# A change to a kernel

A Trainium2 kernel in raw Bass. Each change is traced through the code before it is run; then its result is given, and at the end why.

## The inputs

From the reference program:

~~~python
kernel_name = 'mk_xattn_ffn_d1_seqx_r4_b6be1d'
~~~

The reference program's inputs, by name, type and shape:

~~~text
x: float32 [8, 512, 256]
ctx_1024: float32 [8, 64, 256]
L0_xattn_Wq: float32 [256, 16, 64]
L0_xattn_bq: float32 [16, 64]
L0_xattn_Wk: float32 [256, 16, 64]
L0_xattn_bk: float32 [16, 64]
L0_xattn_Wv: float32 [256, 16, 64]
L0_xattn_bv: float32 [16, 64]
L0_xattn_Wo: float32 [16, 64, 256]
L0_xattn_bo: float32 [256]
L0_ffn_wq: float32 [256, 256]
L0_ffn_wk: float32 [256, 256]
L0_ffn_wv: float32 [256, 256]
L0_ffn_wo: float32 [256, 256]
L0_ffn_w1: float32 [256, 1024]
L0_ffn_w2: float32 [1024, 256]
L0_ffn_w3: float32 [256, 1024]
L0_ffn_attn_norm_w: float32 [256]
L0_ffn_ff_norm_w: float32 [256]
L0_ffn_moe_norm_w: float32 [256]
L0_ffn_router_w: float32 [256, 8]
L0_ffn_ew1: float32 [8, 256, 256]
L0_ffn_ew2: float32 [8, 256, 256]
L0_ffn_ew3: float32 [8, 256, 256]
~~~

## The kernel

This version passes the check below. Parts that the changes do not touch are left out, as marked.

~~~python
from contextlib import ExitStack
import concourse.bass as bass
from concourse import mybir
ALU = mybir.AluOpType
ACT = mybir.ActivationFunctionType
AX = mybir.AxisListType
F32 = mybir.dt.float32
F32R = mybir.dt.float32r
BF16 = mybir.dt.bfloat16
P = 128
B, S, D = 8, 512, 256
T = S // P
KD = D // P
CH, CHD, CK = 16, 64, 64
PAIRS = CH // 2
H, HD = 16, 16
NREP = 6
KREP = NREP * HD
MROWS = 3
G = H // 4
FF = 1024
FB = FF // P
E, EH = 8, 256
EB = EH // P
EPS = 1e-5
REG = S * B + P
MT = 2 * S * B // P + E
EW = (2 * KD + EB) * D
MASKED = -1e30
PBUF = 4
EW_EARLY = 6
Q_PART = (0, 0, 1, 1, 0, 2)
K_PART = (0, 1, 0, 1, 2, 0)
UNITS = 10
CHUNKS = 3
SHIFTS = ((0, 8), (8, 16))
PER = dict(
    x_in=16, kv_in=64, stats=4, stats1=1, mv1=1, rstd1=1, xn1=1, xT1=2, xnT=2, bq=1,
    m_ps=4, m_act=2, m_dve=2, bqk_ps=2, bqk_sb=2, vw_ps=4, vw_sb=4,
    sc_ps=4, sc_add=4, sc_sub=4, sc_exp=4, sc_rec=4, sc_nrm=4,
    pT_ps=8, pT_sb=8, pv_ps=4, xb=1, x1=4, mv2=4, rstd2=4, xn2=4, xT2=2, xn2T=2,
    qk_ps=4, part1=4, rest1=4, part2=4, part3=4, v_ps=4, v_sb=4, lg=4,
    q_out=96, k_out=96, rep_q=96, rep_k=96, z=1,
    gmax=1, gexp=1, mask=1, rank_ps=1, slot=1, slot_copy=1, scat=256, dve_step=41, pool_a=4, pool_n=1,
    a_ps=32, a_max=32, m_part=2, mT_ps=2, mT_sb=2, m_row0=48, m_row1=48,
    b_ps=G * UNITS, b_exp=G * UNITS, va_ps=G * CHUNKS, av_sb=4, avT_ps=4, o_rec=4, o_nrm=4,
    oT_ps=2, oT_sb=2, wo_ps=2, wo_sq=2, wo_ri=1, wo_n=2, hb=1, h=2, yb=1, hT_ps=2, hT_sb=2, hT_lo=2,
    fu_ps=16, fu_th=8, fu_u=8, fu_g=8, fd_ps=8, fd_sq=1, fd_ri=1, fd_n=1, y=1, y_out=16, pool_f=2,
)
AHEAD = dict(fd_n=1, fd_ps=1, y=1, y_out=16)
def scores_of(grp):
    order = [("sc", grp, u) for u in range(6)] + [("va", grp, 0)]
    order += [("sc", grp, u) for u in range(6, 9)] + [("va", grp, 1), ("sc", grp, 9)]
    return order
SCORES = []
# ... lines 56 to 62 left out
CROSS = [
# ... lines 64 to 70 left out
ON_PE = ("x_turn", "m", "bqk", "cs", "vw", "ct", "cv")
def interleaved():
    first, last = CROSS.index(("bqk", 0)), CROSS.index(("ct", 3, 1))
    slots = [i for i, s in enumerate(CROSS) if s[0] in ON_PE and first <= i <= last]
    order, given = [], 0
    for i, s in enumerate(CROSS):
        order.append(s)
        if i in slots:
            want = (slots.index(i) + 1) * len(SCORES) // len(slots)
            order += SCORES[given:want]
            given = want
    return order
STEPS = interleaved() + [
# ... lines 84 to 97 left out
OF_PREVIOUS = ("sc", "va", "out_t")
def of_previous(step):
    return step[0][0] == "f" or step[0] in OF_PREVIOUS or step == ("shift", 1)
def steps_of(attention, net, ahead=True):
    if attention:
        first = [] if net else [("x_stats",), ("x_apply",)]
        return first + [s for s in STEPS if (net or not of_previous(s)) and (ahead or s[0][:2] != "nx")]
    return [("shift", 1), ("f_hb",)] + SCORES + [("out_t", G - 1), ("f_o_turn",), ("f_wo",), ("f_wo_sq",), ("f_o_norm",), ("f_h_turn",), ("f_yb",)]
def ending():
    order = []
    for m in range(FB + 1):
        if m < FB:
            order += [("fu", m, 0), ("fu", m, 1), ("gate", m), ("mix", m), ("fg", m, 0), ("fg", m, 1)]
        if m:
            order += [("fd", m - 1, 0), ("fd", m - 1, 1), ("mix_sq", m - 1), ("mix_y", m - 1)]
    return order + [("f_end",), ("f_scale",)]
def up_banks(b, m):
    return ((0, 1) if b is None else (2, 3)) if m % 2 and (b is None or m < 3) else (4, 5)
def rep_at(h):
    return h % (H // KD) * KD + h // (H // KD)
def score_rows(u):
    if u < 4:
        return [(u, 0, 0)]
    if u < 8:
        return [(u - 4, 1, 0), (u - 4, 3, 384)]
    return [(2 * (u - 8), 2, 0), (2 * (u - 8) + 1, 2, 256)]
def prob_at(j, kb):
    return (j * 512, 2048 + j * 512, 4096 + j * 256, 2048 + j * 512 + 384)[kb]
def xattn_ffn(nc, A, out):
    per = PER
    counted = {}
    with ExitStack() as ctx:
        def sb(name, shape, dt=F32):
            return ctx.enter_context(nc.sbuf_tensor(name, shape, dt))
        def sem(name):
            return ctx.enter_context(nc.semaphore(name))
        freed = sem("freed")
        sems = {n: sem(n) for n in per}
        kv_out = [sem(f"p0_kv_out{i}") for i in range(4)]
        p0 = {n: sem("p0_" + n) for n in ("w_first", "bias_ps", "w_early", "w_mid", "w_late", "norms", "split_hi", "split", "ident", "const", "iota", "tr_ps", "tr_sb", "kv_ps", "kv_sb", "bk")}
        moe = {n: sem("moe_" + n) for n in ("table_step", "table", "ids_off", "ids", "ew_in", "zero", "xT_ps", "xT", "up_ps", "th", "u", "g", "gT_ps", "gT", "dn_ps", "eo")}
        xs_in = [sem(f"xs_in{i}") for i in range(4)]
        ids_in = [sem(f"ids_in{i}") for i in range(4)]
        eo_out = [sem(f"eo_out{i}") for i in range(4)]
        fin = {n: sem("fin_" + n) for n in ("gated", "mix", "sq", "eps", "ri", "scaled", "y", "y_in", "out")}
        got = [sem(f"got{i}") for i in range(PBUF)]
        wq = sb("wq", [P, KD, D])
        wk = sb("wk", [P, KD, D])
        wv = sb("wv", [P, KD, D + E])
# ... lines 147 to 172 left out
        pad_ids = sb("pad_ids", [P, E + 1], mybir.dt.uint32)
        ids_all = sb("ids_all", [P, 2 * B * T], mybir.dt.uint32)
        zeros = sb("zeros", [P, D])
        with nc.sbuf_tensor("hT", [P, 2, KD, S], F32R) as hT:
            pass
        room = sb("room", [P, 28672])
        def part(a, n):
            return room[:, a:a + n]
# ... lines 181 to 202 left out
        ctx_in = part(17408, 1024).rearrange("p (t n) -> p t n", t=4)
        ctxT = part(18432, 1024).rearrange("p (k n) -> p k n", k=KD)
        bias_in = part(19456 + 3 * 512, P)[0:3 * PAIRS, :]
        kv_st = part(19456, 2048).rearrange("p (i n) -> p i n", i=4)
        w13_in = [part(15360 + i * KD * FF, KD * FF).rearrange("p (k n) -> p k n", k=KD) for i in range(2)]
        ew = part(5120, E * EW)
        base2 = 5120 + E * EW
        xs = part(base2, 4 * D).rearrange("p (i n) -> p i n", i=4)
        xsT = part(base2 + 1024, 2 * D).rearrange("p (i n) -> p i n", i=2)
        e_th = part(base2 + 1536, 2 * D).rearrange("p (i n) -> p i n", i=2)
        e_uu = part(base2 + 2048, 2 * D).rearrange("p (i n) -> p i n", i=2)
        e_g = part(base2 + 2560, 2 * D).rearrange("p (i n) -> p i n", i=2)
        e_gT = part(base2 + 3072, 2 * D).rearrange("p (i n) -> p i n", i=2)
        eo = part(base2 + 3584, 4 * D).rearrange("p (i n) -> p i n", i=4)
        xin = sb("xin", [P, T, D])
        x1 = sb("x1", [P, T, D])
        xn = sb("xn", [P, T, D])
        yb = sb("yb", [P, T, D])
        hb = sb("hb", [P, T, D])
        xnT = sb("xnT", [P, KD, S])
        xn2T = sb("xn2T", [P, KD, S])
        o_tok = sb("o_tok", [P, T, D])
        parts = [xnT[:, :, :].rearrange("p k n -> p (k n)").bitcast(BF16).rearrange("p (a n) -> p a n", a=4),
# ... lines 226 to 243 left out
        small = sb("small", [P, 8, T, E])
        lg, g_a, g_b, g_c, mask1, mask2, mask, pos = (small[:, i, :, :] for i in range(8))
        g1 = sb("g1", [P, 8, T])
        maskb = sb("maskb", [P, T, E], BF16)
        ahead = sb("ahead", [P, T + 1, E])
        idx_f = sb("idx_f", [P, T, 2])
        idx_u = sb("idx_u", [P, T * 2], mybir.dt.uint32)
        ids_now = sb("ids_now", [P, T * 2], mybir.dt.uint32)
        ids_in_sb = sb("ids_in_sb", [P, 4], mybir.dt.uint32)
        ids_off = sb("ids_off", [P, 4], mybir.dt.uint32)
        ids_u = sb("ids_u", [P, 4], mybir.dt.uint32)
        spare_off = sb("spare_off", [P, MT], mybir.dt.uint32)
        gate_b = sb("gate_b", [P, T, 2])
        gate_all = sb("gate_all", [P, B * T * 2])
        nm = sb("nm", [P, T, H])
# ... lines 259 to 268 left out
        table = sb("table", [P, 2, MT], mybir.dt.uint32)
        zero_row = sb("zero_row", [P, E], mybir.dt.uint32)
        t_a = xn2T[:, :, :].rearrange("p k n -> p (k n)")[:, 512:512 + 4 * MT].rearrange("p (i j) -> p i j", i=4)
        begun = rest[:, :, :].rearrange("p i n -> p (i n)")[:, 0:MT * E].rearrange("p (j e) -> p j e", e=E)
        pair = part(5120, PBUF * 2 * T * D).rearrange("p (i t k d) -> p i t k d", i=PBUF, t=T, k=2)
        mixed = part(13312, PBUF * T * D).rearrange("p (i t d) -> p i t d", i=PBUF, t=T)
        squares_e = part(17408, PBUF * T * D).rearrange("p (i t d) -> p i t d", i=PBUF, t=T)
        y_home = [part(22016 + i * T * D, T * D).rearrange("p (t d) -> p t d", t=T) for i in range(B - 2)]
        y_home += [xnT[:, :, :].rearrange("p k n -> p (k n)").rearrange("p (t d) -> p t d", t=T)]
        ss_e = sb("ss_e", [P, PBUF, T])
        se_e = sb("se_e", [P, PBUF, T])
        ri_e = sb("ri_e", [P, PBUF, T])
        ps = ctx.enter_context(nc.psum_tensor("ps", [P, 8 * 512], F32))
        def bank(i, n=512, at=0):
            return ps[:, i * 512 + at:i * 512 + at + n]
        def internal(name, shape, dt=F32):
            return nc.dram_tensor(name, shape, dt, kind="Internal").ap()
        kt_d = internal("kt_d", (PAIRS, P, B * CK))
        vt_d = internal("vt_d", (PAIRS, P, B * CK))
        parts_d = internal("parts_d", (3, 2, P, KD, S), BF16)
        y_d = internal("y_d", (B, P, T, D))
        xs_d = internal("xs_d", (E * REG + P, D))
        ids_d = internal("ids_d", (E * REG + P, 1), mybir.dt.uint32)
        pair_d = internal("pair_d", (2 * B * S + (E + 1 + MT) * P, D))
        def done(ins, name, n=1):
            counted[name] = counted.get(name, 0) + n
            return ins.then_inc(sems[name], n)
        def need(eng, b, name, k):
            eng.wait_ge(sems[name], b * per[name] + k + AHEAD.get(name, 0))
        def before(eng, b, name):
            if not (isinstance(b, int) and b == 0):
                eng.wait_ge(sems[name], b * per[name] + AHEAD.get(name, 0))
        def carry_wait():
            nc.vector.memset(spare[:, :], 0.0)
        def in_batches(eng, walk, before_last=lambda: None):
            walk(0, None)
            for b in range(1, B):
                walk(b, b - 1)
            before_last()
            walk(None, B - 1)
        def walked(b, c, end=False):
            return ending() if end else steps_of(b is not None, c is not None, b != B - 1)
        def in_tiles(eng, walk, peeled=1):
            for q in range(peeled):
                walk(q, q == 0, False)
            with eng.Fori(peeled, MT // 4 - 1, 1) as q:
                walk(q, False, False)
            walk(MT // 4 - 1, False, True)
        x_v = A["x"].rearrange("b (t p) d -> b p t d", p=P)
        o_v = out.rearrange("b (t p) d -> b p t d", p=P)
        def at_batch(v, b):
            return v[b:b + 1, :, :, :].rearrange("a p t d -> p (a t) d") if isinstance(b, int) else v[bass.ds(b, 1), :, :, :].rearrange("a p t d -> p (a t) d")
        def span(b, n):
            return slice(b * n, (b + 1) * n) if isinstance(b, int) else bass.ds(b * n, n)
        block = ctx.enter_context(nc.Block())
        @block.sync
        def _(sp):
            def load_x(b):
                before(sp, b, "xb")
                before(sp, b, "xn1")
                done(sp.dma_start(xin[:, :, :], at_batch(x_v, b)), "x_in", 16)
            def load_kv(b):
                before(sp, b, "vw_ps")
                for dst, src in ((k_bd, kt_d), (v_bd, vt_d)):
                    for i in range(2):
                        half = slice(i * CHD, (i + 1) * CHD)
                        done(sp.dma_start(dst[half, :, i * CK:(i + 1) * CK],
                                          src.rearrange("a p n -> p a n")[half, :, span(b, CK)]), "kv_in", 16)
            def send_shifts(b, i):
                first_head, end_head = SHIFTS[i]
                need(sp, b, "mT_sb", i + 1)
                for r in range(MROWS):
                    done(sp.dma_start(q_rep[KREP + r:KREP + r + 1, rep_at(first_head):rep_at(end_head - 1) + 1:KD, :],
                                      mT[r * H + first_head:r * H + end_head, i, :]), f"m_row{i}", 16)
# ... lines 343 to 358 left out
            def load_late_weights():
                for dst, src in ((wq, "L0_ffn_wq"), (wk, "L0_ffn_wk")):
                    sp.dma_start(dst[:, :, :], A[src].rearrange("(k p) n -> p k n", p=P)).then_inc(p0["w_late"], 16)
                sp.dma_start(wv[:, :, 0:D], A["L0_ffn_wv"].rearrange("(k p) n -> p k n", p=P)).then_inc(p0["w_late"], 16)
                sp.dma_start(wv[:, :, D:D + E], A["L0_ffn_router_w"].rearrange("(k p) n -> p k n", p=P)).then_inc(p0["w_late"], 16)
                for dst, src in ((wo, "L0_ffn_wo"), (w13_in[0], "L0_ffn_w1"), (w13_in[1], "L0_ffn_w3"), (w2, "L0_ffn_w2")):
                    sp.dma_start(dst[:, :, :], A[src].rearrange("(k p) n -> p k n", p=P)).then_inc(p0["w_late"], 16)
                for dst, src in ((aw_bc, "L0_ffn_attn_norm_w"), (fw_bc, "L0_ffn_ff_norm_w"), (mw_bc, "L0_ffn_moe_norm_w")):
                    sp.dma_start(dst[:, :], A[src].partition_broadcast(P)).then_inc(p0["w_late"], 16)
            def tiles(q, is_first, is_last):
                for i in range(4):
                    row = sp.value_load(table[0:1, 1, span(q * 4 + i, 1)], min_val=0, max_val=E * REG)
                    if not is_first:
                        sp.wait_ge(moe["xT_ps"], q * 4 + i - 3)
                        sp.sem_inc(freed, 1)
                    sp.dma_start(xs[:, i, :], xs_d[bass.ds(row, P), :]).then_inc(xs_in[i], 16)
            def load_experts(experts):
                for e in experts:
                    up = ew[:, e * EW:e * EW + 2 * KD * D].rearrange("p (k i n) -> p k i n", k=KD, i=2)
                    down = ew[:, e * EW + 2 * KD * D:(e + 1) * EW].rearrange("p (m n) -> p m n", m=EB)
                    for dst, w in ((up[:, :, 0, :], "L0_ffn_ew1"), (up[:, :, 1, :], "L0_ffn_ew3"), (down, "L0_ffn_ew2")):
                        sp.dma_start(dst, A[w][e, :, :].rearrange("(k p) n -> p k n", p=P)).then_inc(moe["ew_in"], 16)
            def experts_first():
                sp.wait_ge(moe["table"], 2)
                for e in range(E):
                    row = sp.value_load(zero_row[0:1, e:e + 1], min_val=0, max_val=E * REG - P)
                    sp.dma_start(xs_d[bass.ds(row, P), :], zeros[:, :]).then_inc(moe["zero"], 16)
                    sp.dma_start(ids_d[bass.ds(row, P), :], pad_ids[:, e:e + 1]).then_inc(moe["zero"], 16)
                sp.dma_start(xs_d[E * REG:, :], zeros[:, :]).then_inc(moe["zero"], 16)
                sp.dma_start(ids_d[E * REG:, :], pad_ids[:, E:E + 1]).then_inc(moe["zero"], 16)
                sp.wait_ge(sems["va_ps"], B * per["va_ps"])
                sp.wait_ge(sems["b_ps"], B * per["b_ps"])
                load_experts(range(EW_EARLY, E))
                sp.wait_ge(moe["zero"], 16 * 2 * (E + 1))
                sp.wait_ge(sems["scat"], B * per["scat"])
                tiles(0, True, False)
            def batch(b, c, end=False):
                if c is not None:
                    send_shifts(c, 1)
                if b is not None:
                    if c is None:
                        load_late_weights()
                    for a in range(4):
                        for i, name in enumerate(("part1", "part2", "part3")):
                            need(sp, b, name, a + 1)
                            done(sp.dma_start(parts_d[i, a // 2, :, a % 2, :], parts[i][:, a, :]), ("q_out", "k_out")[a // 2], 16)
                    if c is not None:
                        need(sp, c, "b_ps", per["b_ps"])
                        sp.sem_inc(freed, 1)
                    need(sp, b, "k_out", per["k_out"])
                    for j in range(NREP):
                        src = parts_d[K_PART[j], 1, :, :, :].rearrange("(h d) a n -> d h (a n)", d=HD)
                        done(sp.dma_start(k_rep[j:KREP:NREP, :, :].rearrange("d (h a) n -> d h (a n)", a=KD), src), "rep_k", 16)
                    if not (isinstance(b, int) and b == B - 1):
                        load_kv(b + 1)
                        load_x(b + 1)
                    send_shifts(b, 0)
                    if b == B - 1:
                        need(sp, b, "pv_ps", per["pv_ps"])
                        need(sp, b, "q_out", per["q_out"])
                        sp.sem_inc(freed, 1)
                        load_experts(range(EW_EARLY))
                if b is None:
                    experts_first()
                elif c is not None:
                    need(sp, c, "y", 1)
                    done(sp.dma_start(at_batch(y_d, c), hb[:, :, :]), "y_out", 16)
            in_batches(sp, batch)
            sp.wait_ge(sems["y_out"], (B - 1) * per["y_out"] + AHEAD["y_out"])
            for q in range(1, B):
                tiles(q, False, False)
                sp.dma_start(y_home[q - 1], at_batch(y_d, q - 1)).then_inc(fin["y_in"], 16)
            with sp.Fori(B, MT // 4, 1) as q:
                tiles(q, False, False)
            sp.wait_ge(moe["dn_ps"], MT)
            for i in range(4):
                sp.wait_ge(eo_out[i], 16 * (MT // 4))
            pairs_v = pair_d[0:2 * B * S, :].rearrange("(b t p k) d -> b p t (k d)", b=B, t=T, k=2)
            def load_pair(n):
                sp.dma_start(pair[:, n % PBUF, :, :, :].rearrange("p t k d -> p t (k d)"), at_batch(pairs_v, n)).then_inc(got[n % PBUF], 16)
            def send_out(n):
                sp.wait_ge(fin["y"], n + 1)
                sp.dma_start(at_batch(o_v, n), y_home[n]).then_inc(fin["out"], 16)
            for n in range(PBUF):
                load_pair(n)
# ... lines 444 to 456 left out
        def _(pool):
# ... lines 458 to 486 left out
            g.memset(ones_b[:, :], 1.0).then_inc(p0["iota"], 1)
            g.memset(zeros[:, :], 0.0).then_inc(p0["iota"], 1)
            g.memset(ahead[:, 0, :], 0.0).then_inc(p0["iota"], 1)
            at = 0
# ... lines 491 to 495 left out
            def carry_wait(i):
                g.tensor_tensor(spare_p[:, i:i + 1], neg_half[:, 0:1], neg_half[:, 0:1], ALU.mult)
            def batch(b, c, end=False):
                steps = {"pool_a": 0, "pool_f": 1 if end else 0}
                def rsqrt(n, dst, src, over, name, count, ve):
                    k, w = steps[count], src.shape[-1]
                    steps[count] += 1
                    done(g.tensor_tensor(ve[:, k, 0:w], src, eps[:, over, 0:w], ALU.add), count)
                    need(pool, n, count, k + 1)
                    done(g.tensor_tensor(dst, ve[:, k, 0:w], neg_half[:, 0:w], ALU.pow), name)
                def crossed(t):
                    need(pool, b, "mv2", t + 1)
                    rsqrt(b, rs2[:, t:t + 1], mv2[:, t, 1:2], 0, "rstd2", "pool_a", ve_a)
                for step in walked(b, c, end):
# ... lines 510 to 512 left out
                        done(g.tensor_tensor(ve_n[:, :], mv1[:, :, 1], eps[:, 0, :], ALU.add), "pool_n")
                        need(pool, n, "pool_n", 1)
                        done(g.tensor_tensor(rs1[:, :], ve_n[:, :], neg_half[:, :], ALU.pow), "rstd1")
                    elif step[0] == "x_turn":
                        if c is None:
                            for i in range(4):
                                pool.wait_ge(kv_out[i], 16 * 2 * PAIRS // 4)
                            pool.wait_ge(p0["bk"], 1)
                        else:
                            need(pool, c, "pT_ps", 2 * T)
                        carry_wait(2)
                        done(g.tensor_copy(bq_bc, bq[:, :].unsqueeze(2).to_broadcast([P, PAIRS, P])), "bq")
                    elif step[0] == "f_hb":
                        before(pool, c, "y_out")
                        need(pool, c, "xn2", T)
                        carry_wait(1)
                        done(g.tensor_copy(hb[:, :, :], xn[:, :, :]), "hb")
                    elif step[0] == "x_bias":
                        if c is not None:
# ... lines 532 to 556 left out
                        done(g.tensor_tensor(yb[:, :, :], yb[:, :, :], o_tok[:, :, :], ALU.add), "yb")
                    elif step[0] == "scatter":
                        need(pool, b, "slot", 1)
                        carry_wait(0)
                        for t in range(T):
                            for k in range(2):
                                done(g.indirect_dma_start(xs_d, bass.IndirectOffsetOnAxis(idx_u[:, 2 * t + k:2 * t + k + 1], 0),
                                                          xn[:, t, :], None), "scat", 16)
                                done(g.indirect_dma_start(ids_d, bass.IndirectOffsetOnAxis(idx_u[:, 2 * t + k:2 * t + k + 1], 0),
                                                          ids_now[:, 2 * t + k:2 * t + k + 1], None), "scat", 16)
                    elif step[0] == "f_end":
                        need(pool, c, "fd_sq", 1)
                        rsqrt(c, ri[:, 1, :], ss[:, 1, :], 1, "fd_ri", "pool_f", ve_f)
                    elif step[0] == "mix_sq":
                        n = step[1]
                        pool.wait_ge(fin["sq"], n + 1)
# ... lines 573 to 585 left out
            in_batches(pool, batch)
            def tiles(q, is_first, is_last):
                for i in range(4):
                    t = q * 4 + i
                    g.tensor_copy(ids_off[:, i:i + 1], spare_off[:, span(t, 1)]).then_inc(moe["ids_off"], 1)
                    pool.wait_ge(moe["ids_off"], t + 1)
                    pool.wait_ge(ids_in[i], q * 16 + 16)
                    g.tensor_tensor(ids_u[:, i:i + 1], ids_in_sb[:, i:i + 1], ids_off[:, i:i + 1], ALU.add).then_inc(moe["ids"], 1)
                    pool.wait_ge(moe["ids"], t + 1)
                    pool.wait_ge(moe["eo"], t + 1)
                    carry_wait(0)
                    g.indirect_dma_start(pair_d, bass.IndirectOffsetOnAxis(ids_u[:, i:i + 1], 0), eo[:, i, :], None).then_inc(eo_out[i], 16)
            pool.wait_ge(moe["table"], 3)
            in_tiles(pool, tiles)
            for i in range(4):
                pool.wait_ge(eo_out[i], 16 * (MT // 4))
            batch(None, B - 1, end=True)
        @block.tensor
        def _(pe):
# ... lines 605 to 629 left out
            def v_at(kb, h):
                return (kb * H + h) * (HD + 1)
            def batch(b, c, end=False):
                def turn(n, src, banks, waits, name, halves=(0, 1)):
                    for t2 in halves:
                        for w, count in waits(t2):
                            need(pe, n, w, count)
                        for k in range(KD):
                            for t in (2 * t2, 2 * t2 + 1):
                                last = tr(bank(banks[t2], P, (k * 2 + t % 2) * P), src[:, t, k * P:(k + 1) * P], ident[:, :])
                        done(last, name)
# ... lines 641 to 830 left out
            in_batches(pe, batch)
            pe.wait_ge(sems["b_exp"], B * per["b_exp"])
            pe.wait_ge(moe["table"], 2)
            pe.wait_ge(moe["ew_in"], 16 * 3 * E)
            def tiles(q, is_first, is_last):
                def turn_x(t, i):
                    pe.wait_ge(xs_in[i % 4], (q + i // 4) * 16 + 16)
                    if not (is_first and i < 2):
                        pe.wait_ge(moe["xT"], t - 1)
                    for k in range(KD):
                        last = tr(bank(i % 2, P, k * P), xs[:, i % 4, k * P:(k + 1) * P], ident[:, :])
                    last.then_inc(moe["xT_ps"], 1)
                def up(t, i):
                    at = pe.value_load(table[0:1, 0, span(t, 1)], min_val=0, max_val=(E - 1) * EW)
                    pe.wait_ge(moe["xT"], t + 1)
                    if not (is_first and i < 2):
                        pe.wait_ge(moe["g"], t - 1)
                    for k in range(KD):
                        last = mm(bank(2 + i % 2), xsT[:, i % 2, k * P:(k + 1) * P], ew[:, bass.ds(at + k * 2 * D, 2 * D)], start=(k == 0), stop=(k == KD - 1))
                    last.then_inc(moe["up_ps"], 1)
                def turn_g(t, i):
                    pe.wait_ge(moe["g"], t + 1)
                    if not (is_first and i < 2):
                        pe.wait_ge(moe["gT"], t - 1)
                    for k in range(EB):
                        last = tr(bank(4 + i % 2, P, k * P), e_g[:, i % 2, k * P:(k + 1) * P], ident[:, :])
                    last.then_inc(moe["gT_ps"], 1)
                def down(t, i):
                    at = pe.value_load(table[0:1, 0, span(t, 1)], min_val=0, max_val=(E - 1) * EW)
                    pe.wait_ge(moe["gT"], t + 1)
                    if not (is_first and i < 2):
                        pe.wait_ge(moe["eo"], t - 1)
                    for m in range(EB):
                        last = mm(bank(6 + i % 2, D), e_gT[:, i % 2, m * P:(m + 1) * P], ew[:, bass.ds(at + KD * 2 * D + m * D, D)], start=(m == 0), stop=(m == EB - 1))
                    last.then_inc(moe["dn_ps"], 1)
                if is_first:
                    turn_x(0, 0)
                for i in range(4):
                    t = q * 4 + i
                    up(t, i)
                    if is_first and i == 2:
                        pe.wait_ge(sems["hT_lo"], B * per["hT_lo"])
                    if not (is_first and i == 0):
                        turn_g(t - 1, (i - 1) % 4 + (0 if i else 8))
# ... lines 875 to 885 left out
        def _(act):
            fn = nc.scalar.activation
            for i in range(6):
                act.wait_ge(p0["tr_ps"], i + 1)
                src = bank(i)
                if i < 2:
                    fn(ctxT[:, i, :], src, ACT.Copy).then_inc(p0["tr_sb"], 1)
                else:
                    k, a0 = (i - 2) // 2, (i - 2) % 2 * 4
                    fn(wqT[:, a0:a0 + 4, k * P:(k + 1) * P], src.rearrange("p (a n) -> p a n", a=4), ACT.Copy).then_inc(p0["tr_sb"], 1)
            for i in range(2 * PAIRS):
                act.wait_ge(p0["kv_ps"], i + 1)
# ... lines 898 to 901 left out
                if i % 2 == 0:
                    fn(kv_st[:, i % 4, :], bank(6 + i % 2), ACT.Identity, bias=bk[:, i // 2:i // 2 + 1], scale=CHD ** -0.5).then_inc(p0["kv_sb"], 1)
                else:
                    fn(kv_st[:, i % 4, :], bank(6 + i % 2), ACT.Identity, bias=bv[:, i // 2:i // 2 + 1]).then_inc(p0["kv_sb"], 1)
            act.wait_ge(p0["kv_sb"], 16)
            def batch(b, c, end=False):
                def spread(n, dst, banks, src_name, name, halves=(0, 1)):
                    for t2 in halves:
                        need(act, n, src_name, t2 + 1)
                        done(fn(dst[:, :, t2 * 2 * P:(t2 + 1) * 2 * P], bank(banks[t2]).rearrange("p (k n) -> p k n", k=KD), ACT.Copy), name)
                for step in walked(b, c, end):
# ... lines 913 to 941 left out
                    elif kind == "qk":
# ... lines 943 to 945 left out
                        if a >= 1:
                            need(act, b, "rest1", a)
                            done(fn(parts[1][:, a - 1, :], rest[:, (a - 1) % 2, :], ACT.Copy), "part2")
                        if a == 3:
                            need(act, b, "rest1", 4)
                            done(fn(parts[1][:, 3, :], rest[:, 1, :], ACT.Copy), "part2")
                    elif kind == "v":
                        t = step[1]
                        need(act, b, "lg", t + 1)
                        if t == 0 and c is not None:
                            need(act, c, "va_ps", per["va_ps"])
                        done(fn(v_heads[:, t, :, 0:HD], bank(t, D).rearrange("p (h d) -> p h d", h=H), ACT.Copy), "v_sb")
                    elif kind == "route" and step[1] == 0:
                        need(act, b, "gmax", 1)
                        done(fn(g_b, g_a, ACT.Exp), "gexp")
                        if c is not None:
                            need(act, c, "b_ps", per["b_ps"])
# ... lines 963 to 966 left out
                        if c is None:
                            act.wait_ge(p0["w_late"], 16 * 11)
                            for w, src in zip((w1, w3), w13_in):
                                fn(w[:, 0, :, :], src, ACT.Copy).then_inc(p0["split_hi"], 1)
                    elif kind == "sc":
                        grp, u = step[1:]
# ... lines 973 to 1023 left out
            def tiles(q, is_first, is_last):
                def x_out(t, i):
                    act.wait_ge(moe["xT_ps"], t + 1)
                    if not (is_first and i < 2):
                        act.wait_ge(moe["up_ps"], t - 1)
                    fn(xsT[:, i % 2, :], bank(i % 2, D), ACT.Copy).then_inc(moe["xT"], 1)
                def eo_copy(t, i, sent):
                    if sent is not None:
                        act.wait_ge(eo_out[i], sent * 16)
                    row = act.value_load(table[0:1, 1, span(t, 1)], min_val=0, max_val=E * REG)
                    act.dma_start(ids_in_sb[:, i:i + 1], ids_d[bass.ds(row, P), :]).then_inc(ids_in[i], 16)
                    act.wait_ge(moe["dn_ps"], t + 1)
                    fn(eo[:, i, :], bank(6 + i % 2, D), ACT.Copy).then_inc(moe["eo"], 1)
                if is_first:
                    x_out(0, 0)
                for i in range(4):
                    t = q * 4 + i
                    act.wait_ge(moe["up_ps"], t + 1)
                    if not (is_first and i < 2):
                        act.wait_ge(moe["u"], t - 1)
                    fn(e_th[:, i % 2, :], bank(2 + i % 2, D), ACT.Tanh, scale=0.5).then_inc(moe["th"], 1)
                    if not (is_last and i == 3):
                        x_out(t + 1, i + 1)
                    if i >= 2:
                        eo_copy(t - 2, i - 2, None if is_first else q)
                    elif not is_first:
                        eo_copy(t - 2, i + 2, None if isinstance(q, int) and q == 1 else q - 1)
                if is_last:
                    eo_copy(t - 1, 2, q)
                    eo_copy(t, 3, q)
            act.wait_ge(moe["zero"], 16 * 2 * (E + 1))
            act.wait_ge(sems["scat"], B * per["scat"])
            in_tiles(act, tiles, 2)
            batch(None, B - 1, end=True)
        @block.vector
        def _(dve):
            v = nc.vector
            dve.wait_ge(p0["bias_ps"], 1)
# ... lines 1062 to 1073 left out
            def chain(ins):
                n_link[0] += 1
                ins.then_inc(moe["table_step"], 1)
                dve.wait_ge(moe["table_step"], n_link[0])
            def make_table():
                dve.wait_ge(sems["slot"], B)
                counts = ahead[:, 0, :]
                v.tensor_tensor(n_tiles[:, :], counts, e_row[:, :], ALU.add).then_inc(moe["table_step"], 1)
                n_link[0] += 1
                dve.wait_ge(moe["table_step"], n_link[0])
                v.tensor_copy(zero_row[:, :], n_tiles[:, :]).then_inc(moe["table"], 1)
                dve.wait_ge(moe["table"], 1)
                chain(v.tensor_tensor(cmp_j[:, :, :], counts.unsqueeze(2).to_broadcast([P, E, S * B // P]),
                                      tile_at[:, :].unsqueeze(1).to_broadcast([P, E, S * B // P]), ALU.is_gt))
# ... lines 1088 to 1108 left out
                chain(v.tensor_tensor(row, row, start, ALU.mult))
                v.tensor_scalar(table[:, 1, :], row, float(E * REG), None, ALU.add).then_inc(moe["table"], 1)
                chain(v.tensor_scalar(start, tile_no[:, :], total, None, ALU.is_ge))
                chain(v.tensor_tensor(start, start, tile_no[:, :], ALU.mult))
                v.tensor_scalar(spare_off[:, :], start, float(P), None, ALU.mult).then_inc(moe["table"], 1)
            def batch(b, c, end=False):
                links = [0]
                def link(ins):
                    links[0] += 1
                    done(ins, "dve_step")
                    need(dve, b, "dve_step", links[0])
                def per_tile(x):
                    return x.unsqueeze(2).to_broadcast([P, T, E])
                def per_expert(x):
                    return x.unsqueeze(1).to_broadcast([P, T, E])
                def normed(t):
                    need(dve, b, "rstd2", t + 1)
                    if t == 0 and c is not None:
                        need(dve, c, "hb", 1)
                        need(dve, c, "scat", per["scat"])
                    done(v.tensor_scalar(xn[:, t, :], x1[:, t, :], mv2[:, t, 0:1], rs2[:, t:t + 1], ALU.subtract, ALU.mult), "xn2")
                for step in walked(b, c, end):
# ... lines 1131 to 1205 left out
                            done(v.tensor_tensor(g_a, lg, per_tile(g1[:, 0, :]), ALU.subtract), "gmax")
# ... lines 1207 to 1222 left out
                                done(v.tensor_tensor(maskb[:, :, :], mask1, mask2, ALU.add), "mask")
                                done(v.tensor_copy(gate_all[:, span(b, 2 * T)], gate_b[:, :, :].rearrange("p t k -> p (t k)")), "slot_copy")
# ... lines 1225 to 1228 left out
                    elif kind == "slots":
# ... lines 1230 to 1235 left out
                        for k, one in enumerate((mask1, mask2)):
                            link(v.tensor_tensor(g_c, pos, one, ALU.mult))
                            link(v.tensor_reduce(idx_f[:, :, k], g_c, AX.X, ALU.add))
                        before(dve, b, "scat")
                        link(v.tensor_copy(idx_u[:, :], idx_f[:, :, :].rearrange("p t k -> p (t k)")))
                        link(v.tensor_copy(ahead[:, 0, :], ahead[:, T, :]))
                        done(v.tensor_copy(ids_now[:, :], ids_all[:, span(b, 2 * T)]), "slot")
                    elif kind == "max":
                        hp, t = step[1:]
                        nmax = hp * T + t
                        need(dve, b, "a_ps", nmax + 1)
                        o = nmax % 2 * 1024
                        pair_ps = ps[:, o:o + 1024].rearrange("p (i n) -> p i n", i=2)[:, :, 0:(t + 1) * P]
                        done(v.tensor_reduce(nm[:, t, 2 * hp:2 * hp + 2], pair_ps, AX.X, ALU.max, negate=True), "a_max")
# ... lines 1250 to 1304 left out
                    elif kind == "mix_y":
# ... lines 1306 to 1313 left out
                        if n < B - 1:
                            v.tensor_tensor(y_home[n], y_home[n], mixed[:, n % PBUF, :, :], ALU.add).then_inc(fin["y"], 1)
                        else:
                            need(dve, c, "yb", 1)
# ... lines 1318 to 1336 left out
                def g_out(t, i):
                    dve.wait_ge(moe["gT_ps"], t + 1)
                    if not (is_first and i < 2):
                        dve.wait_ge(moe["dn_ps"], t - 1)
                    v.tensor_copy(e_gT[:, i % 2, :], bank(4 + i % 2, D)).then_inc(moe["gT"], 1)
# ... lines 1342 to 1358 left out
_INS = ['x', 'ctx_1024', 'L0_xattn_Wq', 'L0_xattn_bq', 'L0_xattn_Wk', 'L0_xattn_bk', 'L0_xattn_Wv', 'L0_xattn_bv',
# ... lines 1360 to 1362 left out
def kernel(**inputs):
# ... lines 1364 to 1368 left out
    for name in _INS:
        a = np.ascontiguousarray(inputs[name])
        arrays[f"in_{name}"] = a
        args[name] = nc.dram_tensor(f"in_{name}", a.shape, mybir.dt.from_np(a.dtype), kind="ExternalInput").ap()
    out = nc.dram_tensor("out_x", (B, S, D), F32, kind="ExternalOutput").ap()
# ... lines 1374 to 1377 left out
~~~

## The check

Each version is built for the chip and then run in the instruction-level simulator with its race detector on. The run must end, and the outputs must be finite and agree with the reference within bounds. A version can fail by a data race, a semaphore race, a deadlock, NaN or inf, wrong values, a read of memory that it has not written, or a refusal by the build. The simulator fills memory that was never written with NaN and refuses most reads of bytes that still belong to an earlier tile. The race detector takes semaphore waits and drains, with what follows from them, as order. Queue order serves between TensorE's matmuls and transposes, except in the row-tile case below; on another engine it does not order a compute instruction's write after an earlier compute instruction's read, whatever the distance. It also counts as data races, when nothing orders them, two engines on one PSUM bank and 32-partition quadrant, reads included; two matmuls from different row tiles of one tiling mode into one bank and quadrant; and two Pool instructions in which different Q7 cores both read or both write the same 16 partitions, the cores being counted from each operand's start partition. A wait on an engine's compute instruction covers its earlier compute instructions. Most reads of SBUF or PSUM bytes last written under another tensor's name are refused, padding included.

## Change 1, to the kernel above

~~~diff
--- before.py
+++ after.py
@@ -24,6 +24,7 @@
 EB = EH // P
 EPS = 1e-5
 REG = S * B + P
+XW = D + 4
 MT = 2 * S * B // P + E
 EW = (2 * KD + EB) * D
 MASKED = -1e30
@@ -41,7 +42,7 @@
     pT_ps=8, pT_sb=8, pv_ps=4, xb=1, x1=4, mv2=4, rstd2=4, xn2=4, xT2=2, xn2T=2,
     qk_ps=4, part1=4, rest1=4, part2=4, part3=4, v_ps=4, v_sb=4, lg=4,
     q_out=96, k_out=96, rep_q=96, rep_k=96, z=1,
-    gmax=1, gexp=1, mask=1, rank_ps=1, slot=1, slot_copy=1, scat=256, dve_step=41, pool_a=4, pool_n=1,
+    gmax=1, gexp=1, mask=1, rank_ps=1, slot=1, xk=1, slot_copy=1, scat=128, dve_step=42, pool_a=4, pool_n=1,
     a_ps=32, a_max=32, m_part=2, mT_ps=2, mT_sb=2, m_row0=48, m_row1=48,
     b_ps=G * UNITS, b_exp=G * UNITS, va_ps=G * CHUNKS, av_sb=4, avT_ps=4, o_rec=4, o_nrm=4,
     oT_ps=2, oT_sb=2, wo_ps=2, wo_sq=2, wo_ri=1, wo_n=2, hb=1, h=2, yb=1, hT_ps=2, hT_sb=2, hT_lo=2,
@@ -137,7 +138,6 @@
         p0 = {n: sem("p0_" + n) for n in ("w_first", "bias_ps", "w_early", "w_mid", "w_late", "norms", "split_hi", "split", "ident", "const", "iota", "tr_ps", "tr_sb", "kv_ps", "kv_sb", "bk")}
         moe = {n: sem("moe_" + n) for n in ("table_step", "table", "ids_off", "ids", "ew_in", "zero", "xT_ps", "xT", "up_ps", "th", "u", "g", "gT_ps", "gT", "dn_ps", "eo")}
         xs_in = [sem(f"xs_in{i}") for i in range(4)]
-        ids_in = [sem(f"ids_in{i}") for i in range(4)]
         eo_out = [sem(f"eo_out{i}") for i in range(4)]
         fin = {n: sem("fin_" + n) for n in ("gated", "mix", "sq", "eps", "ri", "scaled", "y", "y_in", "out")}
         got = [sem(f"got{i}") for i in range(PBUF)]
@@ -206,8 +206,8 @@
         kv_st = part(19456, 2048).rearrange("p (i n) -> p i n", i=4)
         w13_in = [part(15360 + i * KD * FF, KD * FF).rearrange("p (k n) -> p k n", k=KD) for i in range(2)]
         ew = part(5120, E * EW)
-        base2 = 5120 + E * EW
-        xs = part(base2, 4 * D).rearrange("p (i n) -> p i n", i=4)
+        base2 = 5120 + E * EW + 16
+        xs = part(base2 - 16, 4 * XW).rearrange("p (i n) -> p i n", i=4)
         xsT = part(base2 + 1024, 2 * D).rearrange("p (i n) -> p i n", i=2)
         e_th = part(base2 + 1536, 2 * D).rearrange("p (i n) -> p i n", i=2)
         e_uu = part(base2 + 2048, 2 * D).rearrange("p (i n) -> p i n", i=2)
@@ -216,7 +216,9 @@
         eo = part(base2 + 3584, 4 * D).rearrange("p (i n) -> p i n", i=4)
         xin = sb("xin", [P, T, D])
         x1 = sb("x1", [P, T, D])
-        xn = sb("xn", [P, T, D])
+        xn_id = sb("xn_id", [P, T, XW])
+        xn = xn_id[:, :, 0:D]
+        xk_id = part(11264, T * XW).rearrange("p (t w) -> p t w", t=T)
         yb = sb("yb", [P, T, D])
         hb = sb("hb", [P, T, D])
         xnT = sb("xnT", [P, KD, S])
@@ -248,8 +250,6 @@
         ahead = sb("ahead", [P, T + 1, E])
         idx_f = sb("idx_f", [P, T, 2])
         idx_u = sb("idx_u", [P, T * 2], mybir.dt.uint32)
-        ids_now = sb("ids_now", [P, T * 2], mybir.dt.uint32)
-        ids_in_sb = sb("ids_in_sb", [P, 4], mybir.dt.uint32)
         ids_off = sb("ids_off", [P, 4], mybir.dt.uint32)
         ids_u = sb("ids_u", [P, 4], mybir.dt.uint32)
         spare_off = sb("spare_off", [P, MT], mybir.dt.uint32)
@@ -273,7 +273,7 @@
         pair = part(5120, PBUF * 2 * T * D).rearrange("p (i t k d) -> p i t k d", i=PBUF, t=T, k=2)
         mixed = part(13312, PBUF * T * D).rearrange("p (i t d) -> p i t d", i=PBUF, t=T)
         squares_e = part(17408, PBUF * T * D).rearrange("p (i t d) -> p i t d", i=PBUF, t=T)
-        y_home = [part(22016 + i * T * D, T * D).rearrange("p (t d) -> p t d", t=T) for i in range(B - 2)]
+        y_home = [part(22032 + i * T * D, T * D).rearrange("p (t d) -> p t d", t=T) for i in range(B - 2)]
         y_home += [xnT[:, :, :].rearrange("p k n -> p (k n)").rearrange("p (t d) -> p t d", t=T)]
         ss_e = sb("ss_e", [P, PBUF, T])
         se_e = sb("se_e", [P, PBUF, T])
@@ -287,8 +287,7 @@
         vt_d = internal("vt_d", (PAIRS, P, B * CK))
         parts_d = internal("parts_d", (3, 2, P, KD, S), BF16)
         y_d = internal("y_d", (B, P, T, D))
-        xs_d = internal("xs_d", (E * REG + P, D))
-        ids_d = internal("ids_d", (E * REG + P, 1), mybir.dt.uint32)
+        xs_d = internal("xs_d", (E * REG + P, XW))
         pair_d = internal("pair_d", (2 * B * S + (E + 1 + MT) * P, D))
         def done(ins, name, n=1):
             counted[name] = counted.get(name, 0) + n
@@ -370,8 +369,9 @@
                     row = sp.value_load(table[0:1, 1, span(q * 4 + i, 1)], min_val=0, max_val=E * REG)
                     if not is_first:
                         sp.wait_ge(moe["xT_ps"], q * 4 + i - 3)
+                        sp.wait_ge(moe["ids"], q * 4 + i - 3)
                         sp.sem_inc(freed, 1)
-                    sp.dma_start(xs[:, i, :], xs_d[bass.ds(row, P), :]).then_inc(xs_in[i], 16)
+                    sp.dma_start(xs[:, i, 0:D + 1], xs_d[bass.ds(row, P), 0:D + 1]).then_inc(xs_in[i], 16)
             def load_experts(experts):
                 for e in experts:
                     up = ew[:, e * EW:e * EW + 2 * KD * D].rearrange("p (k i n) -> p k i n", k=KD, i=2)
@@ -382,10 +382,10 @@
                 sp.wait_ge(moe["table"], 2)
                 for e in range(E):
                     row = sp.value_load(zero_row[0:1, e:e + 1], min_val=0, max_val=E * REG - P)
-                    sp.dma_start(xs_d[bass.ds(row, P), :], zeros[:, :]).then_inc(moe["zero"], 16)
-                    sp.dma_start(ids_d[bass.ds(row, P), :], pad_ids[:, e:e + 1]).then_inc(moe["zero"], 16)
-                sp.dma_start(xs_d[E * REG:, :], zeros[:, :]).then_inc(moe["zero"], 16)
-                sp.dma_start(ids_d[E * REG:, :], pad_ids[:, E:E + 1]).then_inc(moe["zero"], 16)
+                    sp.dma_start(xs_d[bass.ds(row, P), 0:D], zeros[:, :]).then_inc(moe["zero"], 16)
+                    sp.dma_start(xs_d[bass.ds(row, P), D:D + 1], pad_ids[:, e:e + 1].bitcast(F32), allow_slow_non_contiguous=True).then_inc(moe["zero"], 16)
+                sp.dma_start(xs_d[E * REG:, 0:D], zeros[:, :]).then_inc(moe["zero"], 16)
+                sp.dma_start(xs_d[E * REG:, D:D + 1], pad_ids[:, E:E + 1].bitcast(F32), allow_slow_non_contiguous=True).then_inc(moe["zero"], 16)
                 sp.wait_ge(sems["va_ps"], B * per["va_ps"])
                 sp.wait_ge(sems["b_ps"], B * per["b_ps"])
                 load_experts(range(EW_EARLY, E))
@@ -417,6 +417,7 @@
                         need(sp, b, "pv_ps", per["pv_ps"])
                         need(sp, b, "q_out", per["q_out"])
                         sp.sem_inc(freed, 1)
+                        need(sp, b, "scat", per["scat"])
                         load_experts(range(EW_EARLY))
                 if b is None:
                     experts_first()
@@ -520,6 +521,7 @@
                             pool.wait_ge(p0["bk"], 1)
                         else:
                             need(pool, c, "pT_ps", 2 * T)
+                            need(pool, c, "scat", per["scat"])
                         carry_wait(2)
                         done(g.tensor_copy(bq_bc, bq[:, :].unsqueeze(2).to_broadcast([P, PAIRS, P])), "bq")
                     elif step[0] == "f_hb":
@@ -560,10 +562,9 @@
                         carry_wait(0)
                         for t in range(T):
                             for k in range(2):
+                                need(pool, b, "a_max", 1 * (2 * t + k) + 1)
                                 done(g.indirect_dma_start(xs_d, bass.IndirectOffsetOnAxis(idx_u[:, 2 * t + k:2 * t + k + 1], 0),
-                                                          xn[:, t, :], None), "scat", 16)
-                                done(g.indirect_dma_start(ids_d, bass.IndirectOffsetOnAxis(idx_u[:, 2 * t + k:2 * t + k + 1], 0),
-                                                          ids_now[:, 2 * t + k:2 * t + k + 1], None), "scat", 16)
+                                                          (xn_id, xk_id)[k][:, t, 0:D + 1], None), "scat", 16)
                     elif step[0] == "f_end":
                         need(pool, c, "fd_sq", 1)
                         rsqrt(c, ri[:, 1, :], ss[:, 1, :], 1, "fd_ri", "pool_f", ve_f)
@@ -589,8 +590,8 @@
                     t = q * 4 + i
                     g.tensor_copy(ids_off[:, i:i + 1], spare_off[:, span(t, 1)]).then_inc(moe["ids_off"], 1)
                     pool.wait_ge(moe["ids_off"], t + 1)
-                    pool.wait_ge(ids_in[i], q * 16 + 16)
-                    g.tensor_tensor(ids_u[:, i:i + 1], ids_in_sb[:, i:i + 1], ids_off[:, i:i + 1], ALU.add).then_inc(moe["ids"], 1)
+                    pool.wait_ge(xs_in[i], q * 16 + 16)
+                    g.tensor_tensor(ids_u[:, i:i + 1], xs[:, i, D:D + 1].bitcast(mybir.dt.uint32), ids_off[:, i:i + 1], ALU.add).then_inc(moe["ids"], 1)
                     pool.wait_ge(moe["ids"], t + 1)
                     pool.wait_ge(moe["eo"], t + 1)
                     carry_wait(0)
@@ -951,6 +952,11 @@
                             done(fn(parts[1][:, 3, :], rest[:, 1, :], ACT.Copy), "part2")
                     elif kind == "v":
                         t = step[1]
+                        if t == 0:
+                            need(act, b, "xn2", T)
+                            need(act, b, "pT_ps", 2 * T)
+                            before(act, b, "scat")
+                            done(fn(xk_id[:, :, 0:D], xn, ACT.Copy), "xk")
                         need(act, b, "lg", t + 1)
                         if t == 0 and c is not None:
                             need(act, c, "va_ps", per["va_ps"])
@@ -1030,8 +1036,6 @@
                 def eo_copy(t, i, sent):
                     if sent is not None:
                         act.wait_ge(eo_out[i], sent * 16)
-                    row = act.value_load(table[0:1, 1, span(t, 1)], min_val=0, max_val=E * REG)
-                    act.dma_start(ids_in_sb[:, i:i + 1], ids_d[bass.ds(row, P), :]).then_inc(ids_in[i], 16)
                     act.wait_ge(moe["dn_ps"], t + 1)
                     fn(eo[:, i, :], bank(6 + i % 2, D), ACT.Copy).then_inc(moe["eo"], 1)
                 if is_first:
@@ -1051,8 +1055,6 @@
                 if is_last:
                     eo_copy(t - 1, 2, q)
                     eo_copy(t, 3, q)
-            act.wait_ge(moe["zero"], 16 * 2 * (E + 1))
-            act.wait_ge(sems["scat"], B * per["scat"])
             in_tiles(act, tiles, 2)
             batch(None, B - 1, end=True)
         @block.vector
@@ -1239,7 +1241,10 @@
                         before(dve, b, "scat")
                         link(v.tensor_copy(idx_u[:, :], idx_f[:, :, :].rearrange("p t k -> p (t k)")))
                         link(v.tensor_copy(ahead[:, 0, :], ahead[:, T, :]))
-                        done(v.tensor_copy(ids_now[:, :], ids_all[:, span(b, 2 * T)]), "slot")
+                        ids_b = ids_all[:, span(b, 2 * T)].rearrange("p (t k) -> p t k", k=2)
+                        link(v.tensor_copy(xn_id[:, :, D:D + 1].bitcast(mybir.dt.uint32), ids_b[:, :, 0:1]))
+                        need(dve, b, "xk", 1)
+                        done(v.tensor_copy(xk_id[:, :, D:D + 1].bitcast(mybir.dt.uint32), ids_b[:, :, 1:2]), "slot")
                     elif kind == "max":
                         hp, t = step[1:]
                         nmax = hp * T + t
~~~

### Trace

1. Hunks in order.
 - `XW = D + 4` = 260 is new. `scat` goes 256→128, `dve_step` 41→42, `xk=1` is added, and `ids_in` is removed.
 - `base2` rises by 16. `xs` becomes four slots of 260 words starting at the old base. `y_home` moves to 22032.
 - `xn` becomes a 256-wide view of `xn_id`. `xk_id` is placed in `room` at 11264. `ids_now` and `ids_in_sb` go.
 - `xs_d` is 260 wide and `ids_d` is gone.
 - SP: an extra `ids` wait, 257-wide loads, pad ids sent to column 256, and a `scat` wait before `load_experts(range(EW_EARLY))`.
 - Pool: a `scat` wait at `x_turn`, `a_max` waits in the scatter, one scatter per (t, k), and ids read from `xs`.
 - ACT: a copy into `xk_id`; the id loads and their `zero`/`scat` waits go.
 - DVE: ids are written into column 256 of both buffers.

2. Layout of `room`. EW = (4+2)*256 = 1536, so `ew` is 5120..17408. `xs` is 17408 + 1040 = 18448, and `xsT` starts at 17424+1024 = 18448. `eo` is 21008..22032. `y_home[0]` starts at 22032; six slots end at 28176, under 28672. No printed pair overlaps by the shift. A left-out view above 28160 cannot be excluded.

3. Counts. Scatters: 4*2 DMAs * 16 = 128, equal to `scat=128`. DVE gains one `link`, 41+1 = 42. `xk` has one `done` per batch. `slot` still has one. `moe["zero"]` still receives two DMAs for each of eight experts plus two, 16*2*9 = 288, as waited. These agree.

4. Does `xk_id`, 11264..12304, collide with the experts? Experts 0 to 5 cover 5120..14336, so yes in space. SP does `need(sp, b, "scat", per["scat"])` with b=7, i.e. scat ≥ 7*128+128 = 1024, before that load. All scatter reads have landed by then. Later `pair` (5120..13312) comes after the tile phase. Closed.

5. Does `xk_id` collide with cross attention? Lines 181 to 202 are left out, so the region's other tenants are not visible. The printed waits do bracket it: ACT writes after `need(act, b, "pT_ps", 2 * T)`, and Pool holds `bq_bc` of the next batch until `need(pool, c, "scat", per["scat"])`. The old wait of `bq_bc` on `pT_ps` suggests that the probabilities share this room. A tenant read by the `q_out` DMA would be uncovered by the new ACT waits, but no printed line places one here.

6. `xk_id` through batches.
 - b=0: ACT waits `xn2` 4 and `pT_ps` 8, copies, xk=1. DVE waits xk 1 and writes column 256, slot=1. Pool waits slot 1 and scatters.
 - b=3: ACT waits `scat` 384 before overwriting, so the reads of batches 0 to 2 have landed.
 - b=7: scat 896.
 DVE writes columns 256 only after `before(dve, b, "scat")`. The `xn_id` column write is a `link`, awaited before `slot`. Every source word 0..256 is written before the DMA.

7. Is the ACT read of `xn` ordered before `normed` of the next batch? `normed` waits `scat` of c; the scatter follows `slot`, and `slot` follows the DVE wait on `xk`. The chain covers it. Pool's `hb` read keeps its own wait.

8. Deadlock by `need(pool, b, "a_max", 1 * (2 * t + k) + 1)`: Pool now holds until `a_max` counts 1..8 of the same batch, out of 32. DVE produces these in `max` steps after `a_ps`. A cycle needs a Pool result after the scatter that DVE, PE or ACT wants before the eighth `max`, for instance `rstd1` for an `nx` step. The orders in lines 84 to 97 are left out, so this is open. The printed producers between (`q_out`, `k_out`, `rep_k` on SP, parts on ACT) do not wait on `scat`. ACT's new wait is for earlier batches, and DVE's wait on `xk` needs ACT's `v` step, which waits on neither `slot` nor this batch's scatter. No printed cycle.

9. Scatter operand: the destination is the whole `xs_d`, rows 260 wide, and the source is `[128, 257]`. The row step must be 260, which the full destination supplies; a builder that took the step from the source would misplace rows, and one that compared widths would refuse. Neither behaviour is printed. Offsets from `idx_u` count rows, as before.

10. Bytes read back. SP loads columns 0:257. Column 256 comes from the scatters or from `pad_ids`, columns 0:256 from scatters or `zeros`. SP awaits `zero` 288 and `scat` 1024 before `tiles(0, ...)`. Columns 257..259 are never read. The pad DMA has one-word runs; the flag `allow_slow_non_contiguous=True` is given. The Trainium skill's DMA page treats such runs as slow (read-modify-write under 512 B). Does that disturb neighbours? The zero DMA writes words 0..255 of the same rows with no wait between it and the pad DMA; the named bytes are disjoint, and that page states lost writes for accumulating DMAs and same-byte overlap only.

11. Tile loop, `xs` reuse. Pool waits `xs_in[i]` ≥ 16q+16 and reads `xs[:, i, D]`. SP reloads slot i for t after `xT_ps` ≥ t-3 and `ids` ≥ t-3. For t=4 that is 1: turn_x(0) and the id add of tile 0 are done. For the last t=MT-1 it is MT-4, tile MT-5. Both readers and both waiters of `xs_in[i]` are passed before its next increment, so no semaphore ambiguity arises.

12. Can that new SP wait lock? The load of t needs the id add of t-4, after Pool's wait for `eo` of t-5. In ACT, `eo_copy(t-5)` follows `x_out(t-2)`, which needs the load of t-2 only. No cycle on ACT. PE lookahead is partly left out, but with `turn_x(0, 0)` alone ahead of the loop it is likely one tile. Pool's entry to tiles needs `table` 3 and its finished batches, neither needing SP's tile 4.

13. Removed ACT waits on `zero` and `scat`: they guarded the `ids_d` loads, now gone. ACT's first tile access follows `xT_ps` 1, which follows `xs_in[0]`, which follows SP's same two waits. The last Pool read of `xs` precedes `eo_out`, awaited by SP before `load_pair`, hence before `squares_e` at 17408 reuses the room.

14. Operands: the Pool uint32 add has both inputs and output 32-bit in SBUF. The Trainium skill's GPSIMD page says such an add is exact. Column 256 of slot i starts word-aligned. DVE copies uint32 to a uint32 bitcast; ids stay below 2^24. `ACT.Copy` touches only `0:D`, so id bits never enter arithmetic as floats. SBUF growth is 64 B minus 48 B per partition.

15. Weighing. No fault is established. The open risks are the Pool stall on `a_max` (step 8), the 257-against-260 scatter (step 9) and unseen tenants of `room` (step 5). The riskiest new access is the ACT write of `xk_id`, closed on the printed side by `before(act, b, "scat")`, `pT_ps`, and the `scat` wait ahead of `bq_bc`. The forecast is a pass.

Verdict before the run: it passes the check (chance of passing: 72 in 100).

### Result

The version failed with a data race.

~~~text
RaceCondition: Single-core race (core 0)
WRITE(ids_u) without proper synchronization with prior op READ(ids_u) that updates eo_out0 to 16, but this WRITE only waited on eo_out0 >= 0.
Prior Instruction I-2270 :  PL DMACopy out=[dt.float32@pair_d_set:[[256, 18560], [1, 256]]] in=[dt.float32@room_set+21008:[[28672, 128], [1, 256]], dt.uint32@ids_u_set:[[4, 128], [1, 1]], R[Pool_last_index_2268]] queue=qPoolDynamic mode=Copy oob_is_err=True cce_op=AluOpType.bypass single_packet=False ant_dge_precooked=False  update:S[eo_out0]+=16
Current Instruction I-2321 :  PL TensorTensor wait:S[xs_in0]>=R[Pool_tmp_2318] out=[dt.uint32@ids_u_set:[[4, 128], [1, 1]]] in=[dt.uint32@room_set+17664:[[28672, 128], [1, 1]], dt.uint32@ids_off_set:[[4, 128], [1, 1]]] op=AluOpType.add  update:S[moe_ids]++1
~~~

## Trying a fix

I-2270 is the scatter of a tile in slot 0: it reads `eo` at 21008 and `ids_u` column 0, and updates `eo_out0` to 16. I-2321 is the id add four tiles later, overwriting that column after waiting only for `xs_in0`. Formerly Pool waited for `ids_in[i]`, and ACT issued that load only after `act.wait_ge(eo_out[i], sent * 16)`, so the scatter's end came with it. The change to `pool.wait_ge(xs_in[i], q * 16 + 16)` lost this: SP's reload follows `xT_ps` and `ids`, not the send. `moe["eo"]` is awaited only after the add. Pool must see `eo_out[i]` at 16q, its q earlier sends, before the add. A direct wait supplies that without tying the id add to `eo`. `ids_off` and the `xs` slots keep cover through `moe["ids"]`.

~~~diff
--- before.py
+++ after.py
@@ -592,4 +592,6 @@
                     pool.wait_ge(moe["ids_off"], t + 1)
                     pool.wait_ge(xs_in[i], q * 16 + 16)
+                    if not is_first:
+                        pool.wait_ge(eo_out[i], q * 16)
                     g.tensor_tensor(ids_u[:, i:i + 1], xs[:, i, D:D + 1].bitcast(mybir.dt.uint32), ids_off[:, i:i + 1], ALU.add).then_inc(moe["ids"], 1)
                     pool.wait_ge(moe["ids"], t + 1)
~~~

Before the add of round q, slot i has had exactly q scatters, so 16q means that all have landed and no later increment can fill the count. The sends were issued earlier on Pool and wait for nothing later, so no cycle arises. Counts and space stay unchanged. A second fault may still hide in the rest of the tile loop or the ending, likely around `y_home` at 28160 and above or a left-out reader, but the printed chains hold. A pass is favoured. Chance of passing: 87 in 100.

The patched version passed the check.

The patched version passed the check and was not run on a chip. The pass confirms that the wait for `eo_out[i]` closes the race, and no further fault showed. It restores the old order, so the id add can again no longer overlap the slot's earlier scatter; the rest of the change stays. Moving `pool.wait_ge(moe["eo"], t + 1)` above the add would likely serve too. The forecast's worry about `y_home` was a guess at left-out lines.

## Why change 1 failed

A DMA's read of its offsets lasts until its semaphore has the full count, and the issuing queue alone does not hold back a later write of them. The rule comes from the message; the Trainium skill's DMA page likewise gives completion as the author's only DMA order. Before the change, ACT's wait on the earlier scatter reached Pool through the id load's semaphore. Harm on a chip is unclear (not run).

The trace in hindsight. Step 13 is where the fault was missed: what it states holds, but of the orders that went with the id load it treats only the `zero` and `scat` waits. It never asks what the deleted `act.dma_start(ids_in_sb...)` and its `ids_in[i]` passed on. The wait just above the two deleted lines in `eo_copy` shows the answer.

Step 11 tested slot reuse for `xs` only. The same trip, t=4, rewrites `ids_u[:, 0:1]` while tile 0's scatter may still hold it. The preceding Pool wait on `moe["eo"]`, ≥ 4 for tile 3, proves ACT's copies through tile 3, not that tile 0's scatter has landed. ACT's wait for tile 0's scatter comes in `eo_copy(4)`, which Pool awaits after the write.

The `a_max` waits, the 257-wide scatter and the placement of `xk_id`, which step 15 lists as risks, all stand in the patched version, so none of the three was a fault under the check. The printed sums for layout, `scat`, `zero` and byte growth recount correctly.

To carry over. When a DMA and its semaphore are removed and a consumer is moved to another semaphore, list every wait the old issuing engine made before that DMA. Then check each buffer the consumer rewrites, here the scatter's offsets `ids_u`, against the completion of the DMAs that still read it.
